# Order of the sync queue's feature and layer-1 weight loads against the layer-0 basis loads in `move_basis`

A Trainium2 kernel in raw Bass, reviewed for correctness before it was run.

## The reference

~~~python
import numpy as np
import jax
import jax.numpy as jnp
def _softmax(x, axis=-1):
    return jax.nn.softmax(x, axis=axis)
def _gelu(x):
    return jax.nn.gelu(x, approximate=True)
def _silu(x):
    return jax.nn.silu(x)
def _sigmoid(x):
    return jax.nn.sigmoid(x)
def _layernorm(x, axis=-1, eps=1e-05):
    m = jnp.mean(x, axis=axis, keepdims=True)
    v = jnp.var(x, axis=axis, keepdims=True)
    return (x - m) / jnp.sqrt(v + eps)
def _scatter_add(tgt, idx, src, axis=0):
    return tgt.at[idx].add(src)
def _segment_sum(src, seg, n):
    return jax.ops.segment_sum(src, seg, n)
kernel_name = 'mk_gnn_resnorm_d2_gnn_r8_237d4e'
def setup_inputs(seed: int=0):
    np.random.seed(seed)
    _w = jnp.asarray
    def _rec_inputs():
        import jax
        import jax.numpy as jnp
        _gk = jax.random.key(seed)
        x = -0.000202 + 1 * jax.random.normal(jax.random.fold_in(_gk, 1), (6250, 128), jnp.float32)
        src = jax.random.randint(jax.random.fold_in(_gk, 2), (100000,), 0, 6250, jnp.int32)
        dst = jnp.minimum((6250 * jax.random.uniform(jax.random.fold_in(_gk, 3), (100000,)) ** 2.0).astype(jnp.int32), 49999)
        _o = jnp.argsort(dst, stable=True)
        src = src[_o]
        dst = dst[_o]
        edge_attr_3 = -0.000451519 + 1.00018 * jax.random.normal(jax.random.fold_in(_gk, 12), (100000, 3), jnp.float32)
        edge_weight = jax.random.uniform(jax.random.fold_in(_gk, 13), (100000,), jnp.float32, 0.0, 5)
        return (x, src, dst, edge_attr_3, edge_weight)
    x, src, dst, edge_attr_3, edge_weight = _rec_inputs()
    def _L0_gnn_setup():
        import jax, jax.numpy as jnp
        import numpy as np
        N_NODES = 6250
        N_EDGES = 200000
        CHANNELS = 128
        EXPANSION = 50
        CUTOFF = 5.0
        LOG2 = 0.6931471805599453
        def shifted_softplus(x):
            return jax.nn.softplus(x) - LOG2
        def gaussian_smearing(r, cutoff=CUTOFF, n=EXPANSION):
            centers = jnp.linspace(0.0, cutoff, n, dtype=r.dtype)
            delta = centers[1] - centers[0]
            coef = 1.0 / (2.0 * delta * delta)
            d = r[:, None] - centers[None, :]
            return jnp.exp(-coef * d * d)
        key = jax.random.key(seed)
        ks = jax.random.split(key, 12)
        C, F = (CHANNELS, EXPANSION)
        def lin(k, fan_in, shape):
            bound = 1.0 / np.sqrt(fan_in)
            return jax.random.uniform(k, shape, jnp.float32, -bound, bound)
        return {'features': jax.random.normal(ks[0], (N_NODES, C), jnp.float32), 'edge_distances': jax.random.uniform(ks[1], (N_EDGES,), jnp.float32) * CUTOFF, 'W_lin': lin(ks[2], C, (C, C)), 'Wf1': lin(ks[3], F, (F, C)), 'bf1': lin(ks[4], F, (C,)), 'Wf2': lin(ks[5], C, (C, C)), 'bf2': lin(ks[6], C, (C,)), 'Wm1': lin(ks[7], C, (C, C)), 'bm1': lin(ks[8], C, (C,)), 'Wm2': lin(ks[9], C, (C, C)), 'bm2': lin(ks[10], C, (C,)), 'senders': jax.random.randint(ks[11], (N_EDGES,), 0, N_NODES, jnp.int32), 'receivers': jax.random.randint(jax.random.fold_in(key, 99), (N_EDGES,), 0, N_NODES, jnp.int32)}
    _L0_gnn_all = _L0_gnn_setup()
    _L0_gnn_in = {k: v for k, v in _L0_gnn_all.items() if k in ('W_lin', 'Wf1', 'bf1', 'Wf2', 'bf2', 'Wm1', 'bm1', 'Wm2', 'bm2')}
    del _L0_gnn_all
    def _L1_gnn_setup():
        import jax, jax.numpy as jnp
        import numpy as np
        N = 6250
        E = 100000
        MUL = 32
        NB = 8
        R_MAX = 1.0
        AVG = 16.0
        SQ3 = 3.0 ** 0.5
        def _radial_embedding(r):
            x = jnp.clip(r / R_MAX, 0.0, 1.0)
            centers = jnp.arange(NB, dtype=jnp.float32) / (NB - 1)
            sigma = 1.0 / (NB - 1)
            emb = jnp.exp(-0.5 * ((x[:, None] - centers[None, :]) / sigma) ** 2)
            emb = emb * NB ** 0.5 * (r <= R_MAX).astype(jnp.float32)[:, None]
            return emb
        key = jax.random.key(seed)
        k = jax.random.split(key, 12)
        inp = {'node_feats': jax.random.normal(k[0], (N, 4 * MUL), dtype=jnp.float32), 'edge_vec': jax.random.normal(k[1], (E, 3), dtype=jnp.float32), 'edge_length': jax.random.uniform(k[2], (E,), dtype=jnp.float32), 'senders': jax.random.randint(k[3], (E,), 0, N, dtype=jnp.int32), 'receivers': jax.random.randint(k[4], (E,), 0, N, dtype=jnp.int32), 'num_nodes': N, 'W_up0': jax.random.normal(k[5], (MUL, MUL), dtype=jnp.float32), 'W_up1': jax.random.normal(k[6], (MUL, MUL), dtype=jnp.float32), 'mlp_w0': jax.random.normal(k[7], (NB, 64), dtype=jnp.float32) / NB ** 0.5, 'mlp_b0': jnp.zeros((64,), dtype=jnp.float32), 'mlp_w1': jax.random.normal(k[8], (64, 64), dtype=jnp.float32) / 8.0, 'mlp_b1': jnp.zeros((64,), dtype=jnp.float32), 'mlp_w2': jax.random.normal(k[9], (64, 4 * MUL), dtype=jnp.float32) / 8.0, 'mlp_b2': jnp.zeros((4 * MUL,), dtype=jnp.float32), 'W_out0': jax.random.normal(k[10], (2 * MUL, MUL), dtype=jnp.float32), 'W_out1': jax.random.normal(k[11], (2 * MUL, MUL), dtype=jnp.float32)}
        return inp
    _L1_gnn_all = _L1_gnn_setup()
    _L1_gnn_in = {k: v for k, v in _L1_gnn_all.items() if k in ('W_up0', 'W_up1', 'mlp_w0', 'mlp_b0', 'mlp_w1', 'mlp_b1', 'mlp_w2', 'mlp_b2', 'W_out0', 'W_out1')}
    del _L1_gnn_all
    return {'x': x, 'src': src, 'dst': dst, 'edge_attr_3': edge_attr_3, 'edge_weight': edge_weight, 'L0_gnn_W_lin': _L0_gnn_in['W_lin'], 'L0_gnn_Wf1': _L0_gnn_in['Wf1'], 'L0_gnn_bf1': _L0_gnn_in['bf1'], 'L0_gnn_Wf2': _L0_gnn_in['Wf2'], 'L0_gnn_bf2': _L0_gnn_in['bf2'], 'L0_gnn_Wm1': _L0_gnn_in['Wm1'], 'L0_gnn_bm1': _L0_gnn_in['bm1'], 'L0_gnn_Wm2': _L0_gnn_in['Wm2'], 'L0_gnn_bm2': _L0_gnn_in['bm2'], 'L1_gnn_W_up0': _L1_gnn_in['W_up0'], 'L1_gnn_W_up1': _L1_gnn_in['W_up1'], 'L1_gnn_mlp_w0': _L1_gnn_in['mlp_w0'], 'L1_gnn_mlp_b0': _L1_gnn_in['mlp_b0'], 'L1_gnn_mlp_w1': _L1_gnn_in['mlp_w1'], 'L1_gnn_mlp_b1': _L1_gnn_in['mlp_b1'], 'L1_gnn_mlp_w2': _L1_gnn_in['mlp_w2'], 'L1_gnn_mlp_b2': _L1_gnn_in['mlp_b2'], 'L1_gnn_W_out0': _L1_gnn_in['W_out0'], 'L1_gnn_W_out1': _L1_gnn_in['W_out1']}
def reference(x, src, dst, edge_attr_3, edge_weight, L0_gnn_W_lin, L0_gnn_Wf1, L0_gnn_bf1, L0_gnn_Wf2, L0_gnn_bf2, L0_gnn_Wm1, L0_gnn_bm1, L0_gnn_Wm2, L0_gnn_bm2, L1_gnn_W_up0, L1_gnn_W_up1, L1_gnn_mlp_w0, L1_gnn_mlp_b0, L1_gnn_mlp_w1, L1_gnn_mlp_b1, L1_gnn_mlp_w2, L1_gnn_mlp_b2, L1_gnn_W_out0, L1_gnn_W_out1):
    import jax
    import jax.numpy as jnp
    def _L0_gnn_ref(features, edge_distances, W_lin, Wf1, bf1, Wf2, bf2, Wm1, bm1, Wm2, bm2, senders, receivers):
        import jax, jax.numpy as jnp
        import numpy as np
        N_NODES = 6250
        N_EDGES = 200000
        CHANNELS = 128
        EXPANSION = 50
        CUTOFF = 5.0
        LOG2 = 0.6931471805599453
        def shifted_softplus(x):
            return jax.nn.softplus(x) - LOG2
        def gaussian_smearing(r, cutoff=CUTOFF, n=EXPANSION):
            centers = jnp.linspace(0.0, cutoff, n, dtype=r.dtype)
            delta = centers[1] - centers[0]
            coef = 1.0 / (2.0 * delta * delta)
            d = r[:, None] - centers[None, :]
            return jnp.exp(-coef * d * d)
        h = features @ W_lin.T
        basis = gaussian_smearing(edge_distances)
        ef = shifted_softplus(basis @ Wf1 + bf1) @ Wf2 + bf2
        messages = h[senders] * ef
        agg = jax.ops.segment_sum(messages, receivers, num_segments=N_NODES)
        return shifted_softplus(agg @ Wm1 + bm1) @ Wm2 + bm2
    def _L1_gnn_ref(node_feats, edge_vec, edge_length, senders, receivers, num_nodes, W_up0, W_up1, mlp_w0, mlp_b0, mlp_w1, mlp_b1, mlp_w2, mlp_b2, W_out0, W_out1):
        import jax, jax.numpy as jnp
        import numpy as np
        N = 6250
        E = 100000
        MUL = 32
        NB = 8
        R_MAX = 1.0
        AVG = 16.0
        SQ3 = 3.0 ** 0.5
        def _radial_embedding(r):
            x = jnp.clip(r / R_MAX, 0.0, 1.0)
            centers = jnp.arange(NB, dtype=jnp.float32) / (NB - 1)
            sigma = 1.0 / (NB - 1)
            emb = jnp.exp(-0.5 * ((x[:, None] - centers[None, :]) / sigma) ** 2)
            emb = emb * NB ** 0.5 * (r <= R_MAX).astype(jnp.float32)[:, None]
            return emb
        f32 = jnp.float32
        rhat = edge_vec / (jnp.linalg.norm(edge_vec, axis=-1, keepdims=True) + 1e-12)
        Y1 = SQ3 * rhat
        emb = _radial_embedding(edge_length)
        h = jax.nn.silu(emb @ mlp_w0 + mlp_b0)
        h = jax.nn.silu(h @ mlp_w1 + mlp_b1)
        w = (h @ mlp_w2 + mlp_b2).reshape(-1, 4, MUL)
        s = node_feats[:, :MUL]
        v = node_feats[:, MUL:].reshape(-1, MUL, 3)
        xs = s @ W_up0 / f32(MUL) ** 0.5
        xv = jnp.einsum('nmc,mk->nkc', v, W_up1) / f32(MUL) ** 0.5
        ss = xs[senders]
        vv = xv[senders]
        m0 = w[:, 0] * ss
        m1 = w[:, 1][:, :, None] * ss[:, :, None] * Y1[:, None, :]
        m2 = w[:, 2][:, :, None] * vv
        m3 = w[:, 3] * (jnp.einsum('emc,ec->em', vv, Y1) / SQ3)
        mid_s = jnp.concatenate([m0, m3], axis=1)
        mid_v = jnp.concatenate([m1, m2], axis=1)
        msg_s = jax.ops.segment_sum(mid_s, receivers, num_segments=num_nodes)
        msg_v = jax.ops.segment_sum(mid_v, receivers, num_segments=num_nodes)
        out_s = msg_s @ W_out0 / f32(2 * MUL) ** 0.5
        out_v = jnp.einsum('nmc,mk->nkc', msg_v, W_out1) / f32(2 * MUL) ** 0.5
        out = jnp.concatenate([out_s, out_v.reshape(-1, 3 * MUL)], axis=1)
        return out / max(AVG, 1e-08)
    x = _layernorm(x + _L0_gnn_ref(x, edge_weight, L0_gnn_W_lin, L0_gnn_Wf1, L0_gnn_bf1, L0_gnn_Wf2, L0_gnn_bf2, L0_gnn_Wm1, L0_gnn_bm1, L0_gnn_Wm2, L0_gnn_bm2, src, dst), axis=-1)
    x = _layernorm(x + _L1_gnn_ref(x, edge_attr_3, edge_weight, src, dst, 6250, L1_gnn_W_up0, L1_gnn_W_up1, L1_gnn_mlp_w0, L1_gnn_mlp_b0, L1_gnn_mlp_w1, L1_gnn_mlp_b1, L1_gnn_mlp_w2, L1_gnn_mlp_b2, L1_gnn_W_out0, L1_gnn_W_out1), axis=-1)
    return x
_drawn_inputs = setup_inputs
def setup_inputs(seed=0):
    import zlib
    import numpy as np
    out = dict(_drawn_inputs(seed))
    spreads = {'L1_gnn_mlp_b0': (0.0, 0.8), 'L1_gnn_mlp_b1': (0.0, 0.645), 'L1_gnn_mlp_b2': (0.0, 0.331)}
    factors = {'L0_gnn_Wf1': 4.781,
     'L0_gnn_bf1': 5.941,
     'L0_gnn_Wf2': 3.679,
     'L0_gnn_bf2': 2.755,
     'L0_gnn_bm1': 3.297}
    for name, (base, spread) in spreads.items():
        noise = np.random.default_rng([zlib.crc32(name.encode()), seed]).standard_normal(out[name].shape)
        drawn = base * np.exp(spread * noise) if base else spread * noise
        out[name] = jnp.asarray(drawn.astype(out[name].dtype))
    for name, factor in factors.items():
        out[name] = (out[name] * factor).astype(out[name].dtype)
    return out
~~~

## The kernel before

This version passed the check below.

Parts that the change does not touch are left out, as marked.

~~~python
from contextlib import ExitStack
import math
import numpy as np
import concourse.bass as bass
from concourse import mybir
F32 = mybir.dt.float32
BF16 = mybir.dt.bfloat16
I32 = mybir.dt.int32
I16 = mybir.dt.int16
ALU = mybir.AluOpType
ACT = mybir.ActivationFunctionType
AXES = mybir.AxisListType
P = 128
HALF_CHUNKS = 4
HALF = HALF_CHUNKS * P
SLOTS = 4
PAIR = 2 * HALF
WINDOW = 128
UNIT_TILES = 4
LN_EPS = 1e-5
EXP_CAP = 40.0
RADIAL, CUTOFF = 50, 5.0
BESSEL = 8
MUL = 32
HIDDEN = 64
AVG_DEGREE = 16.0
SPREAD = 64
ROWS = RADIAL + BESSEL
FAR = 64.0
# ... lines 30 to 33 left out
class Counter:
    def __init__(self, eng=None, it=0):
        self.eng, self.it, self.known = eng, it, {}
    def value(self, scale, offset):
        if self.eng is None:
            return offset
        if (scale, offset) not in self.known:
            self.known[scale, offset] = self.eng.snap(self.it * scale + offset)
        return self.known[scale, offset]
class Half:
    def __init__(self, rel, count, counter=None):
        self.rel, self.count, self.counter = rel, count, counter or Counter()
        self.slot, self.pair_slot, self.parity = rel % SLOTS, rel // 2 % 2, rel % 2
    def real(self):
        return self.counter.eng is not None or 0 <= self.rel < self.count
    def before(self, k):
        return Half(self.rel - k, self.count, self.counter)
    def number(self, scale=1, plus=0):
        return self.counter.value(SLOTS * scale, self.rel * scale + plus)
    def upto(self, back=0):
        return self.counter.value(SLOTS, self.rel + 1 - back)
    def pair_upto(self, back=0):
        return self.counter.value(SLOTS // 2, self.rel // 2 + 1 - back)
    def pair(self):
        return self.counter.value(SLOTS // 2, self.rel // 2)
    def uses(self, scale, back=0):
        return self.counter.value(scale, (self.rel // SLOTS + 1 - back) * scale)
def wait(eng, sem, value):
    if not isinstance(value, int) or value > 0:
        eng.wait_ge(sem, value)
def for_halves(eng, iterations, step, behind):
    count = iterations * SLOTS
    peeled = min(2, iterations)
    for n in range(peeled * SLOTS):
        step(Half(n, count))
    if iterations > peeled:
        with eng.Fori(peeled, iterations) as it:
            counter = Counter(eng, it)
            for s in range(SLOTS):
                step(Half(s, count, counter))
    for n in range(count, count + behind):
        step(Half(n, count))
class Unit:
    def __init__(self, rel, tiles, rows, counter=None):
        self.rel, self.tiles, self.rows, self.counter = rel, tiles, rows, counter or Counter()
        self.slot = rel % 2
        self.cols = tiles * P if rows == P else rows
    def upto(self, back=0):
        return self.counter.value(2, self.rel + 1 - back)
    def uses(self, scale, back=0):
        return self.counter.value(scale, (self.rel // 2 + 1 - back) * scale)
    def tile(self, scale=1, plus=0):
        return self.counter.value(2 * UNIT_TILES * scale, self.rel * UNIT_TILES * scale + plus)
def fixed_unit(number, nodes):
    if number < 0 or number * UNIT_TILES * P >= nodes:
# ... lines 89 to 92 left out
    return Unit(number, tiles, min(P, left))
def for_units(eng, nodes, step, behind):
    whole = nodes // (UNIT_TILES * P) // 2
    units = -(-nodes // (UNIT_TILES * P))
# ... lines 97 to 99 left out
    if whole > peeled:
        with eng.Fori(peeled, whole) as it:
            counter = Counter(eng, it)
            for s in range(2):
                step(lambda k: Unit(s - k, UNIT_TILES, P, counter))
    for n in range(2 * whole, units + behind):
        step(lambda k: fixed_unit(n - k, nodes))
def each_unit(eng, nodes, step):
    def own(back):
        if back(0) is not None:
            step(back(0))
    for_units(eng, nodes, own, 0)
def build(nc, x, src, dst, edge_attr, edge_weight, W_lin, Wf1, bf1, Wf2, bf2, Wm1, bm1, Wm2, bm2,
          W_up0, W_up1, mlp_w0, mlp_b0, mlp_w1, mlp_b1, mlp_w2, mlp_b2, W_out0, W_out1, out, ctx):
# ... lines 114 to 123 left out
    all_windows = width // WINDOW
    assert chans == P and pairs <= P and all_windows % 2 == 0
    def sb(name, shape, dt=F32):
        return ctx.enter_context(nc.sbuf_tensor(name, shape, dt))
    def sem(name):
        return ctx.enter_context(nc.semaphore(name))
    def sems(name, n):
        return [sem(f"{name}{i}") for i in range(n)]
    h_dram = nc.dram_tensor("h_table", (nodes, P), F32).ap()
    v_dram = nc.dram_tensor("up_table", (nodes, P), F32).ap()
    near_dram = nc.dram_tensor("near_lengths", (halves, HALF), F32).ap()
    emb_dram = nc.dram_tensor("radial_embedding", (pairs, 2 * BESSEL, HALF), F32).ap()
# ... lines 136 to 166 left out
    srcT = sb("srcT", [P, pairs, pair_chunks])
    dstT = sb("dstT", [P, pairs, pair_chunks])
    relT = sb("relT", [P, pairs, pair_chunks])
    dirT = sb("dirT", [P, pairs, pair_chunks, 3])
    bases = sb("bases", [1, halves], I32)
    wt_rows = sb("wt_rows", [pairs, PAIR])
    all_chunks = pairs * pair_chunks
    attr = scratch[0:pairs, 0:3 * PAIR]
    squares = scratch[:, 3 * PAIR:3 * PAIR + 3 * all_chunks]
    norm = scratch[:, 3 * PAIR + 3 * all_chunks:3 * PAIR + 4 * all_chunks]
    assert 3 * PAIR + 4 * all_chunks <= width
    sent = sb("sent", [P, SLOTS, HALF_CHUNKS, P])
    picks = sb("picks", [P, 2, 2 * HALF_CHUNKS], I32)
    basis = sb("basis", [P, 2, HALF])
    soft = sb("soft", [P, 2, HALF])
    hid = sb("hid", [P, 2, HALF])
    src_i = sb("src_i", [pairs, PAIR], I32)
    dst_i = sb("dst_i", [pairs, PAIR], I32)
    msg = sb("msg", [P, 2, HALF_CHUNKS, 2 * P + MUL])
    dots = sb("dots", [P, 2, HALF_CHUNKS, 3, MUL])
    dot = sb("dot", [P, 2, HALF_CHUNKS, MUL])
    onehot = sb("onehot", [P, 2, HALF_CHUNKS, WINDOW])
    emb_in = sb("emb_in", [2 * BESSEL, 2, HALF])
    h1 = sb("h1", [P, 2, HALF])
    h2 = sb("h2", [P, 2, HALF])
    msg_flat = msg[:, :, :, :].rearrange("p a b c -> p (a b c)")
    src_f, rel2 = msg_flat[0:pairs, 0:PAIR], msg_flat[0:pairs, PAIR:2 * PAIR]
    rel_f = rel2.rearrange("g (a b) -> g a b", b=HALF)
    def rows_of(like):
        return like[0:pairs, :, :].rearrange("p a b -> p (a b)")
    fits, beyond = rows_of(h1), rows_of(h2)
    unit_in = sb("unit_in", [P, 2, UNIT_TILES, P])
    unit_T = sb("unit_T", [P, 2, UNIT_TILES * P])
    unit_out = sb("unit_out", [P, 2, UNIT_TILES, P])
    stage = sent[:, :, :, :].rearrange("p (s k) j c -> p s k (j c)", k=2)
    stats = sb("stats", [P, 2, UNIT_TILES, 6])
    all_stats = sb("all_stats", [P, tiles, 6])
    moments = sb("moments", [P, 3, tiles])
    rstd = sb("rstd", [P, tiles])
    bank = [ctx.enter_context(nc.psum_tensor(f"bank{i}", [P, HALF], F32)) for i in range(8)]
    quads = [b[:, :].rearrange("p (j c) -> p j c", j=4) for b in bank]
    filtA = [bank[i] for i in (0, 1, 6, 7)]
    filtB = quads[2:4]
    winps = bank[4:6]
    s_const = sem("s_const")
    s_ident = sem("s_ident")
    s_measuring = sem("s_measuring")
    s_gathering = sem("s_gathering")
    s_pool = sem("s_pool")
    d_rows = sems("d_rows", 4)
    s_near, d_near = sem("s_near"), sem("d_near")
    d_wlin, d_weights, d_bias = sem("d_wlin"), sem("d_weights"), sem("d_bias")
    d_x, d_bases, d_up = sem("d_x"), sem("d_bases"), sem("d_up")
    d_bparts = sem("d_bparts")
    s_blocks = sem("s_blocks")
    s_dve = sem("s_dve")
    s_own = sem("s_own")
    s_wT, s_wTc = sem("s_wT"), sem("s_wTc")
    s_turn, s_turned = sem("s_turn"), sem("s_turned")
    s_act = sem("s_act")
    s_weights = sem("s_weights")
    s_flag, s_fits = sem("s_flag"), sem("s_fits")
    d_emb = sems("d_emb", 2)
    s_norm = sem("s_norm")
    def unit_sems(phase):
        by_dma = {k: sems(f"{phase}_{k}", 2) for k in ("loaded", "stored")}
        return by_dma | {k: sem(f"{phase}_{k}") for k in
                         ("normed", "turned", "copied", "product", "ready")}
    def dense_sems(phase):
        return {k: sem(f"{phase}_{k}") for k in
                ("staged", "first", "capped", "soft_e", "soft_l", "hidden", "second", "added", "stats")}
    table0, table1 = unit_sems("tab0"), unit_sems("tab1")
    dense0, dense1 = dense_sems("den0"), dense_sems("den1")
    s_var, s_rstd = sems("s_var", 2), sems("s_rstd", 2)
    s_out = sems("s_out", 2)
    s_ynorm = sem("s_ynorm")
    s_zeroed = sem("s_zeroed")
    def edge_sems(layer):
        by_dma = {"r_in": sems(f"L{layer}_r_in", 2), "landed": sems(f"L{layer}_landed", SLOTS)}
        own = (("squared", "basis", "capped", "exped", "logged", "soft"),
               ("act1", "filt2", "act2", "dots", "scaled", "dot"))[layer]
        return by_dma | {k: sem(f"L{layer}_{k}") for k in
                         ("picked", "filt1", "filt", "msg", "window", "added") + own}
    L0, L1 = edge_sems(0), edge_sems(1)
    every = [{k: sems(f"every{n}_{k}", 2) for k in ("onehot", "window", "added")} for n in range(2)]
    block = ctx.enter_context(nc.Block())
    def at(start, size):
        return slice(start, start + size) if isinstance(start, int) else bass.ds(start, size)
    def by_chunk(tile_T, h):
        return tile_T[:, :, :].rearrange("p a b -> p (a b)")[:, at(h.number(HALF_CHUNKS), HALF_CHUNKS)]
    @block.gpsimd
    def _(pool):
        g = nc.gpsimd
        g.memset(ident[:], 0.0).then_inc(s_pool, 1)
        pool.wait_ge(s_pool, 1)
        g.affine_select(out=ident[:], in_=ident[:], compare_op=ALU.not_equal, fill=1.0, base=0,
                        pattern=[[-1, P]], channel_multiplier=1).then_inc(s_ident, 1)
        made = [0]
        def constant(ins):
            made[0] += 1
            ins.then_inc(s_const, 1)
            pool.wait_ge(s_const, made[0])
        pool.wait_ge(s_ident, 1)
        constant(g.memset(ones[:], 1.0))
        constant(g.memset(ones_bf[:], 1.0))
        constant(g.memset(eps[:], LN_EPS))
        constant(g.memset(half_const[:], 0.5))
        constant(g.memset(basis[:], 0.0))
        for part in (neg_centers[0:SPREAD, :], neg_centers[SPREAD:P, :]):
            constant(g.iota(part, [[0, 1]], base=0, channel_multiplier=1,
                            allow_small_or_imprecise_dtypes=True))
        for row, n in ((iota, WINDOW), (windows_iota, all_windows * WINDOW)):
            constant(g.iota(row[:], [[1, n]], base=0, channel_multiplier=0,
                            allow_small_or_imprecise_dtypes=True))
        pool.dma_start(bases[:], dst.rearrange("(a n e) -> a n e", a=1, e=HALF)[:, :, 0],
                     allow_slow_non_contiguous=True)\
            .then_inc(d_bases, 16)
        for s in range(2):
            pool.dma_start(Wf1_sb[s * SPREAD:s * SPREAD + RADIAL, :], Wf1).then_inc(d_weights, 16)
        for w_sb, w in ((Wf2_sb, Wf2), (Wm1_sb, Wm1), (Wm2_sb, Wm2)):
            pool.dma_start(w_sb[:], w).then_inc(d_weights, 16)
        pool.dma_start(bf1_c, bf1.rearrange("(p a) -> p a", a=1)).then_inc(d_bias, 16)
        pool.dma_start(bm1_c, bm1.rearrange("(p a) -> p a", a=1)).then_inc(d_bias, 16)
        for s in range(2):
            pool.dma_start(b0_c[s * HIDDEN:(s + 1) * HIDDEN, :],
                         mlp_b0.rearrange("(p a) -> p a", a=1)).then_inc(d_bias, 16)
            pool.dma_start(b1_c[s * HIDDEN:(s + 1) * HIDDEN, :],
                         mlp_b1.rearrange("(p a) -> p a", a=1)).then_inc(d_bias, 16)
        for i, b in enumerate((bf2, bm2, mlp_b2)):
            pool.dma_start(brow[:, i, :], b.rearrange("(a c) -> a c", a=1)).then_inc(d_bias, 16)
        def table_stored(sm):
            for s in range(2):
                pool.wait_ge(sm["stored"][s], 16 * (last_unit // 2 + (s <= last_unit % 2)))
        def gather(sm, table):
            def step(h):
                if h.parity == 0:
                    wait(pool, sm["picked"], h.pair_upto())
                wait(pool, sm["msg"], h.upto(SLOTS))
                pool.sem_inc(s_gathering, 1)
                for j in range(HALF_CHUNKS):
                    pick = picks[:, h.pair_slot, (h.parity) * HALF_CHUNKS + j:
                                 (h.parity) * HALF_CHUNKS + j + 1]
                    pool.indirect_dma_start(sent[:, h.slot, j, :], None, table,
                                            bass.IndirectOffsetOnAxis(pick, 0))\
                        .then_inc(sm["landed"][h.slot], 16)
            for_halves(pool, iterations, step, 0)
        table_stored(table0)
        gather(L0, h_dram)
        pool.wait_ge(dense0["first"], last_unit + 1)
        pool.wait_ge(s_norm, 3)
        g.memset(sums[:, :, :], 0.0).then_inc(s_zeroed, 1)
        table_stored(table1)
        gather(L1, v_dram)
    @block.sync
    def _(sp):
        sp.dma_start(src_i[:], src.rearrange("(g e) -> g e", e=PAIR)).then_inc(d_rows[0], 16)
        sp.dma_start(W_lin_sb[:], W_lin).then_inc(d_wlin, 16)
        def load_x(u):
            wait(sp, table0["turned"], u.upto(2))
            rows = x[at(u.tile(P), u.cols), :]
            sp.dma_start(unit_in[0:u.rows, u.slot, 0:u.tiles, :],
                         rows.rearrange("(t p) c -> p t c", p=u.rows))\
                .then_inc(table0["loaded"][u.slot], 16)
        each_unit(sp, nodes, load_x)
        sp.wait_ge(s_near, 1)
        sp.dma_start(near_dram.rearrange("(g a) e -> g (a e)", a=2), wt_rows[:]).then_inc(d_near, 16)
        sp.wait_ge(s_weights, 1)
        for part in range(3):
            sp.dma_start(bias3[part:part + 1, :, :], bparts[:, part, :])\
                .then_inc(d_bparts, 16)
        wt_halves = edge_weight.rearrange("(n e) -> n e", e=HALF)
        whole = nodes // P
        pieces = 4
        assert whole % pieces == 0
        def load_features(piece):
            n = whole // pieces
            some = slice(piece * n, (piece + 1) * n)
            rows = x[some.start * P:some.stop * P, :].rearrange("(t p) c -> p t c", p=P)
            sp.dma_start(x_sb[:, some, :], rows).then_inc(d_x, 16)
            if piece == 0 and nodes % P:
                sp.dma_start(x_sb[0:nodes % P, whole, :], x[whole * P:nodes, :]).then_inc(d_x, 16)
        def load_layer1_weights():
            sp.wait_ge(s_blocks, 1)
            for s in range(2):
                sp.dma_start(w0_sb[s * BESSEL:(s + 1) * BESSEL, s * HIDDEN:(s + 1) * HIDDEN], mlp_w0)\
                    .then_inc(d_up, 16)
                sp.dma_start(w1_sb[s * HIDDEN:(s + 1) * HIDDEN, s * HIDDEN:(s + 1) * HIDDEN], mlp_w1)\
                    .then_inc(d_up, 16)
                sp.dma_start(w2_sb[s * HIDDEN:(s + 1) * HIDDEN, :], mlp_w2).then_inc(d_up, 16)
            sp.dma_start(W_up_sb[0:MUL, 0:MUL], W_up0).then_inc(d_up, 16)
            for c in range(3):
                cs = slice(MUL * (c + 1), MUL * (c + 2))
                sp.dma_start(W_up_sb[MUL + c:P:3, cs], W_up1).then_inc(d_up, 16)
                sp.dma_start(W_out_in[cs, 0, :], W_out1[MUL:2 * MUL, :]).then_inc(d_up, 16)
                sp.dma_start(W_out_in[cs, 1, :], W_out1[0:MUL, :]).then_inc(d_up, 16)
            sp.dma_start(W_out_in[0:MUL, 0, :], W_out0[0:MUL, :]).then_inc(d_up, 16)
            sp.dma_start(W_out_in[0:MUL, 1, :], W_out0[MUL:2 * MUL, :]).then_inc(d_up, 16)
        def move_basis(h):
            if h.parity:
                return
            if h.counter.eng is None and h.pair() < pieces:
                load_features(h.pair())
                if h.pair() == 2:
                    load_layer1_weights()
            g = h.pair_slot
            b = h.before(2)
            pair_b = b.pair()
            read, stored = h.upto(3), h.uses(32, 1)
            if h.real():
                wait(sp, d_emb[g], stored)
                wait(sp, L0["filt1"], read)
                for s in range(2):
                    first = s * SPREAD
                    sp.dma_start(basis[first:first + RADIAL, g, :],
                                 wt_halves[at(h.number(1, s), 1), :].broadcast_to([RADIAL, HALF]))\
                        .then_inc(L0["r_in"][g], 16)
                    sp.dma_start(basis[first + RADIAL:first + ROWS, g, :],
                                 near_dram[at(h.number(1, s), 1), :].broadcast_to([BESSEL, HALF]))\
                        .then_inc(L0["r_in"][g], 16)
            if b.real():
                g = b.pair_slot
                wait(sp, L0["basis"], b.pair_upto())
                for s in range(2):
                    sp.dma_start(emb_dram[at(pair_b, 1), s * BESSEL:(s + 1) * BESSEL, :]
                                 .rearrange("a k e -> (a k) e"),
                                 basis[s * SPREAD + RADIAL:s * SPREAD + ROWS, g, :])\
                        .then_inc(d_emb[g], 16)
        sp.wait_ge(s_const, 9)
        sp.wait_ge(d_near, 16)
        for_halves(sp, iterations, move_basis, 2)
        def load_embedding(h):
            if h.parity:
                return
            g = h.pair_slot
            wait(sp, L1["filt1"], h.pair_upto(2))
            sp.dma_start(emb_in[:, g, :], emb_dram[at(h.pair(), 1), :, :].rearrange("a k e -> (a k) e"))\
                .then_inc(L1["r_in"][g], 16)
        for s in range(2):
            sp.wait_ge(d_emb[s], 32 * iterations)
        for_halves(sp, iterations, load_embedding, 0)
        def store_out(u):
            wait(sp, s_ynorm, u.upto())
            rows = out[at(u.tile(P), u.cols), :]
            sp.dma_start(rows.rearrange("(t p) c -> p t c", p=u.rows),
                         unit_out[0:u.rows, u.slot, 0:u.tiles, :]).then_inc(s_out[u.slot], 16)
        each_unit(sp, nodes, store_out)
        for s in range(2):
            sp.wait_ge(s_out[s], 16 * (last_unit // 2 + (s <= last_unit % 2)))
    @block.scalar
    def _(act):
        a = nc.scalar
        act.dma_start(dst_i[:], dst.rearrange("(g e) -> g e", e=PAIR)).then_inc(d_rows[1], 16)
        act.dma_start(attr, edge_attr.rearrange("(g e) c -> g (e c)", e=PAIR)).then_inc(d_rows[3], 16)
        act.dma_start(wt_rows[:], edge_weight.rearrange("(g e) -> g e", e=PAIR))\
            .then_inc(d_rows[2], 16)
        act.wait_ge(s_wT, 1)
        a.activation(W_linT[:], bank[6][:, 0:P], ACT.Copy).then_inc(s_wTc, 1)
        def copy_tables(sm, table, scale):
            def step(back):
                u, b = back(0), back(2)
                if u is not None:
                    wait(act, sm["turned"], u.upto())
                    wait(act, sm["product"], u.upto(2))
                    a.activation(unit_T[:, u.slot, 0:u.cols], bank[u.slot][:, 0:u.cols], ACT.Copy)\
                        .then_inc(sm["copied"], 1)
                if b is not None:
                    wait(act, sm["product"], b.upto())
                    wait(act, sm["stored"][b.slot], b.uses(16, 1))
                    rows_b = unit_out[0:b.rows, b.slot, 0:b.tiles, :]
                    a.activation(rows_b, quads[2 + b.slot][0:b.rows, 0:b.tiles, :], ACT.Copy,
                                 scale=scale).then_inc(sm["ready"], 1)
                    wait(act, sm["ready"], b.upto())
                    rows = table[at(b.tile(P), b.cols), :].rearrange("(t p) c -> p t c", p=b.rows)
                    act.dma_start(rows, rows_b).then_inc(sm["stored"][b.slot], 16)
            for_units(act, nodes, step, 2)
        copy_tables(table0, h_dram, 1.0)
        act.wait_ge(s_norm, 1)
        a.activation(norm, norm, ACT.Sqrt).then_inc(s_norm, 1)
        a.preload_act_table_set("natural_log_exp_and_others")
        def pick(sm, h):
            for s in range(2):
                wait(act, sm["landed"][h.slot + s], h.uses(64, 1))
            cols2 = srcT[:, :, :].rearrange("p a b -> p (a b)")[:, at(h.number(HALF_CHUNKS), 2 * HALF_CHUNKS)]
            a.activation(picks[:, h.pair_slot, :], cols2, ACT.Copy)\
                .then_inc(sm["picked"], 1)
        def make_basis(h):
            g = h.pair_slot
            used = slice(0, SPREAD + ROWS)
            rows = basis[used, g, :]
            wait(act, L0["r_in"][g], h.uses(64))
            a.activation(rows, rows, ACT.Square, bias=neg_centers[used, :])\
                .then_inc(L0["squared"], 1)
            wait(act, L0["squared"], h.pair_upto())
            a.activation(rows, rows, ACT.Exp, scale=exp_scale[used, :], bias=exp_bias[used, :])\
                .then_inc(L0["basis"], 1)
        def soft_log(sm, parity, n, cols_n, use):
            wait(act, sm["capped"], use)
            tile_ = soft[:, parity, 0:cols_n]
            a.activation(tile_, tile_, ACT.Exp).then_inc(sm[n[0]], 1)
            wait(act, sm[n[0]], use)
            a.activation(tile_, tile_, ACT.Ln, scale=0.5, bias=half_const[:, :])\
                .then_inc(sm[n[1]], 1)
        def layer0(h):
            if h.parity == 0 and h.real():
                pick(L0, h)
                make_basis(h)
            b = h.before(2)
            if b.real():
                soft_log(L0, b.parity, ("exped", "logged"), HALF, b.upto())
        act.wait_ge(s_turned, 2)
        act.wait_ge(s_weights, 1)
        for_halves(act, iterations, layer0, 2)
        def dense_log(u):
            soft_log(dense0, u.slot, ("soft_e", "soft_l"), u.cols, u.upto())
        each_unit(act, nodes, dense_log)
        def root(i):
            act.wait_ge(s_var[i], last_unit + 2)
            a.activation(rstd[:], moments[:, 1, :], ACT.Sqrt, bias=eps[:, :]).then_inc(s_rstd[i], 1)
        root(0)
        copy_tables(table1, v_dram, 1.0 / math.sqrt(MUL))
        def layer1(h):
            if h.parity == 0 and h.real():
                pick(L1, h)
                g = h.pair_slot
                wait(act, L1["filt1"], h.pair_upto())
                wait(act, L1["filt2"], h.pair_upto(2))
                a.activation(h1[:, g, :], bank[0][:], ACT.Silu, bias=b0_c).then_inc(L1["act1"], 1)
            if h.parity == 1:
                b = h.before(1)
                if b.real():
                    g = b.pair_slot
                    wait(act, L1["filt2"], b.pair_upto())
                    wait(act, L1["filt"], b.upto(3))
                    a.activation(h2[:, g, :], bank[1][:], ACT.Silu, bias=b1_c)\
                        .then_inc(L1["act2"], 1)
        for_halves(act, iterations, layer1, 0)
        def stage_sums(u):
            wait(act, dense1["second"], u.upto(2))
            n = u.cols
            a.activation(stage[:, u.slot, :, 0:n], sums[:, :, at(u.tile(P), n)], ACT.Copy)\
                .then_inc(dense1["staged"], 1)
        act.wait_ge(L1["added"], halves)
        each_unit(act, nodes, stage_sums)
        root(1)
    @block.tensor
    def _(pe):
        t_ = nc.tensor
        pe.wait_ge(s_ident, 1)
        pe.wait_ge(d_wlin, 16)
        t_.transpose(bank[6][:, 0:P], W_lin_sb[:], ident[:]).then_inc(s_wT, 1)
        turns = [0]
        def turn_rows(rows):
            if turns[0] >= 2:
                pe.wait_ge(s_turned, turns[0] - 1)
            for j, r in enumerate(rows):
                last = t_.transpose(quads[6 + turns[0] % 2][:, j, 0:pairs], r,
                                    ident[0:pairs, 0:pairs])
            last.then_inc(s_turn, 1)
            turns[0] += 1
        def turn_all(tile_rows):
            for j in range(0, pair_chunks, 4):
                turn_rows([tile_rows[:, (j + i) * P:(j + i + 1) * P] for i in range(4)])
        pe.wait_ge(s_wTc, 1)
        pe.wait_ge(s_dve, 1)
        turn_all(src_f)
        pe.wait_ge(s_dve, 2)
        turn_all(dst_f[:, :])
        pe.wait_ge(d_rows[3], 16)
        for c in range(3):
            turn_rows([attr[:, j * P * 3 + c:((j + 1) * P - 1) * 3 + c + 1:3] for j in range(4)])
            turn_rows([attr[:, j * P * 3 + c:((j + 1) * P - 1) * 3 + c + 1:3] for j in range(4, 8)])
        pe.wait_ge(s_dve, 3)
        turn_all(rel2)
        def turn_unit(sm, u):
            if sm is table0:
                wait(pe, sm["loaded"][u.slot], u.uses(16))
            else:
                wait(pe, sm["normed"], u.upto())
            wait(pe, sm["copied"], u.upto(2))
            for t in range(u.tiles):
                last = t_.transpose(bank[u.slot][:, t * P:t * P + u.rows],
                                    unit_in[0:u.rows, u.slot, t, :], ident[0:u.rows, 0:u.rows])
            last.then_inc(sm["turned"], 1)
        def product_unit(sm, u, weight):
            wait(pe, sm["copied"], u.upto())
            wait(pe, sm["ready"], u.upto(2))
            for t in range(u.tiles):
                last = t_.matmul(quads[2 + u.slot][0:u.rows, t, :],
                                 unit_T[:, u.slot, t * P:t * P + u.rows], weight[:],
                                 start=True, stop=True)
            last.then_inc(sm["product"], 1)
        def tables(sm, weight):
            def step(back):
                if back(0) is not None:
                    turn_unit(sm, back(0))
                if back(1) is not None:
                    product_unit(sm, back(1), weight)
            for_units(pe, nodes, step, 1)
        tables(table0, W_linT)
        pe.wait_ge(s_fits, 1)
        pe.wait_ge(s_const, 1)
        pe.wait_ge(s_turned, 12)
        t_.matmul(bank[6][0:1, 0:1], fits_row[:], ones[0:pairs, :], start=True, stop=True)\
            .then_inc(s_flag, 1)
        def products(out_bank, n_tiles, rows, lhs, weight, which):
            for j in range(n_tiles):
                t_.matmul(out_bank[0:rows, j, :], lhs(j), weight, start=(j == 0), stop=False,
                          skip_group_check=True)
            return t_.matmul(out_bank[0:rows, 0:n_tiles, :], ones_bf[:, 0:rows],
                             bias3[:, which:which + 1, :].broadcast_to([3, n_tiles, P]),
                             start=False, stop=True, skip_group_check=True)
        def window_sums(sm, h, outputs):
            p = h.parity
            wait(pe, sm["msg"], h.upto())
            b = h.before(2)
            wait(pe, sm["added"], b.upto())
            ps = winps[p][:, :].rearrange("p (k n) -> p k n", n=WINDOW)
            for k in range(outputs):
                for j in range(HALF_CHUNKS):
                    last = t_.matmul(ps[:, k, :], msg[:, p, j, k * P:(k + 1) * P],
                                     onehot[:, p, j, :], start=(j == 0),
                                     stop=(j == HALF_CHUNKS - 1))
            last.then_inc(sm["window"], 1)
        def every_window(sm, ev, h, outputs):
            p = h.parity
            first = h.number(all_windows // 2)
            with pe.Fori(1, all_windows // 2 + 1) as i:
                use = pe.snap(i + first)
# ... lines 595 to 651 left out
        def layer1(h):
            if h.parity == 0 and h.real():
                hidden1(h)
            b = h.before(1)
            if h.parity == 1 and b.real():
                second1(b)
            b = h.before(3)
# ... lines 659 to 684 left out
        def dense_first(u):
            n = u.cols
            wait(pe, dense0["hidden"], u.upto(2))
            t_.matmul(filtA[u.slot][:, 0:n], Wm1_sb[:], sums[:, 0, at(u.tile(P), n)],
# ... lines 689 to 695 left out
        def dense(back):
            if back(0) is not None:
                dense_first(back(0))
            if back(2) is not None:
                dense_second(back(2))
        pe.wait_ge(L0["added"], halves)
# ... lines 702 to 722 left out
    def _(dve):
# ... lines 724 to 873 left out
        def loop_layer(step, lag):
# ... lines 875 to 890 left out
            if iterations > peeled:
                with dve.Fori(peeled, iterations) as it:
                    counter = Counter(dve, it)
                    values = load_bases(counter.value(SLOTS, -lag), SLOTS)
                    steps_of([Half(s, count, counter) for s in range(SLOTS)], 0, values)
            values = load_bases(count - lag, lag)
            steps_of([Half(n, count) for n in range(count, count + lag)], 0, values)
# ... lines 898 to 960 left out
        def norm_stats(sm, u, moved):
            rows = slice(0, u.rows)
            here = x_sb[rows, at(u.tile(), u.tiles), :]
# ... lines 964 to 967 left out
            for t in range(u.tiles):
                last = v.bn_stats(stats[rows, u.slot, t, :],
                                  x_sb[rows, at(u.tile(1, t), 1), :].rearrange("p a c -> p (a c)"))
            last.then_inc(sm["stats"], 1)
            wait(dve, sm["stats"], u.upto())
            v.tensor_scalar(all_stats[rows, at(u.tile(), u.tiles), :], stats[rows, u.slot, 0:u.tiles],
                            1.0, None, ALU.mult).then_inc(moved, 1)
        def dense(back):
            u = back(0)
            if u is not None:
                n = u.cols
                wait(dve, dense0["hidden"], u.upto(2))
# ... lines 980 to 982 left out
            u = back(1)
            if u is not None:
                n = u.cols
                wait(dve, dense0["soft_l"], u.upto())
                wait(dve, dense0["second"], u.upto(2))
                v.scalar_tensor_tensor(out=hid[:, u.slot, 0:n], in0=filtA[u.slot][:, 0:n],
                                       scalar=bm1_s, in1=soft[:, u.slot, 0:n], op0=ALU.add,
                                       op1=ALU.max).then_inc(dense0["hidden"], 1)
            if back(3) is not None:
                wait(dve, dense0["second"], back(3).upto())
                norm_stats(dense0, back(3), s_var[0])
# ... lines 994 to 1020 left out
        def normalise(u, target, t):
            rows = slice(0, u.rows)
            col = u.tile(1, t)
# ... lines 1024 to 1027 left out
        def norm_rows(u):
# ... lines 1029 to 1034 left out
            v.tensor_scalar(x_sb[rows, at(u.tile(), u.tiles), :],
# ... lines 1036 to 1058 left out
def kernel(**inputs):
# ... lines 1060 to 1078 left out
    args = [nc.dram_tensor(f"in_{k}", a.shape, mybir.dt.from_np(a.dtype), kind="ExternalInput").ap()
            for k, a in arrays.items()]
    args.append(nc.dram_tensor("out", x.shape, F32, kind="ExternalOutput").ap())
# ... lines 1082 to 1086 left out
~~~

## The change

During the first pairs of layer 0 the sync queue also brings in `x_sb` in four pieces and the layer-1 weights. The change puts these bulk loads behind the small basis loads and embedding stores of the same step. It starts them one pair later, so that the first `basis` rows are not queued behind features. The layer-1 weights follow the final feature piece.

~~~diff
--- before.py
+++ after.py
@@ -363,12 +363,8 @@
             sp.dma_start(W_out_in[0:MUL, 1, :], W_out0[MUL:2 * MUL, :]).then_inc(d_up, 16)
         def move_basis(h):
             if h.parity:
                 return
-            if h.counter.eng is None and h.pair() < pieces:
-                load_features(h.pair())
-                if h.pair() == 2:
-                    load_layer1_weights()
             g = h.pair_slot
             b = h.before(2)
             pair_b = b.pair()
             read, stored = h.upto(3), h.uses(32, 1)
@@ -390,8 +386,12 @@
                     sp.dma_start(emb_dram[at(pair_b, 1), s * BESSEL:(s + 1) * BESSEL, :]
                                  .rearrange("a k e -> (a k) e"),
                                  basis[s * SPREAD + RADIAL:s * SPREAD + ROWS, g, :])\
                         .then_inc(d_emb[g], 16)
+            if h.counter.eng is None and 0 < h.pair() <= pieces:
+                load_features(h.pair() - 1)
+                if h.pair() == pieces:
+                    load_layer1_weights()
         sp.wait_ge(s_const, 9)
         sp.wait_ge(d_near, 16)
         for_halves(sp, iterations, move_basis, 2)
         def load_embedding(h):
~~~

## The check

The check is the build for the chip, then a run in the instruction-level simulator with its race detector on. The run must end, and the outputs must be finite and agree with the reference within bounds. The ways it can end:

A. it passes
B. a data race: two accesses to the same memory (SBUF, PSUM or DRAM) that nothing orders, a PSUM bank conflict among them
C. a semaphore race: a wait that different increments can meet, or an increment or clear that is not ordered with a wait and can change what the wait sees
D. deadlock or hang: instructions wait on each other for ever, whether the build finds the cycle, the simulator stops, or the run times out
E. NaN or inf turns up in an output or on the way
F. wrong values: finite, but they differ from the reference by more than the check allows
G. a read of memory that was never written or still holds another tile's data, or an access out of bounds
H. the build refuses the kernel: no space, an operand or instruction that the hardware rules do not allow, or a check of the builder such as low-precision accumulation
I. the chip stops the program with an error

## The review, before the run

**Least trusted place: the new guard in `move_basis`.** The line is `if h.counter.eng is None and 0 < h.pair() <= pieces:` with `pieces = 4`. It must fire for pairs 1, 2, 3 and 4. The old guard, `h.pair() < pieces`, needed pairs 0 to 3.

Which pairs have `counter.eng is None` is set by `for_halves`. It peels `peeled = min(2, iterations)` iterations of `SLOTS = 4` halves, so n = 0..7. `pair()` without an engine is `rel // 2`, so the even halves 0, 2, 4, 6 give pairs 0, 1, 2, 3.

The next halves come from `Half(s, count, counter)` inside `eng.Fori(peeled, iterations)`, where `counter.eng` is the engine. The guard is therefore false for them, and pair 4 is run only there. The step is traced once for the loop body, with a register value as the pair number.

The tail runs `range(count, count + behind)` with `behind = 2`. The 100000 edges must be padded for the `e=PAIR` rearranges, and 98 pairs of 1024 make 196 halves and 49 iterations. The tail halves are then 196 and 197, and the even one is pair 98, which is not `<= 4`.

The calls actually emitted:
- pair 0: none
- pair 1: `load_features(0)`
- pair 2: `load_features(1)`
- pair 3: `load_features(2)`
- pair 4, unpeeled: nothing, so `load_features(3)` and `load_layer1_weights()` are never emitted

**Semaphore counts.** `whole = 6250 // 128 = 48`, so a piece is 12 tiles and the remainder is 106 rows. `d_x` should receive 4 piece DMAs plus 1 remainder DMA, 5 × 16 = 80. It now receives 4 × 16 = 64.

`d_up` should receive 6 (w0, w1, w2 twice) + 1 (`W_up0`) + 9 (three per `c`) + 2 (`W_out0`) = 18 DMAs, 288. It now receives 0.

The waits on these two semaphores are in parts not shown. The earlier version passed with the race detector on, so the readers of `x_sb`, `W_up_sb`, `w0_sb`, `w1_sb`, `w2_sb` and `W_out_in` very likely wait for the full counts. No other visible code raises `d_x` or `d_up`, so those waits can never be met.

**How it spreads.** If the vector engine stops before the layer-0 statistics, `s_var[0]` stays short. Then `act.wait_ge(s_var[i], last_unit + 2)` in `root(0)` never passes, and ACT never starts `copy_tables(table1, ...)`. The pool queue stops in `table_stored(table1)`. The sync queue stops in `load_embedding` once `wait(sp, L1["filt1"], h.pair_upto(2))` becomes positive. If a `d_up` wait comes first, the same queues stop for lack of layer-1 weights.

**Other suspicions, closed:**
- Basis traffic: the DMAs on `basis`, the `d_emb`, `L0["filt1"]` and `L0["basis"]` waits and their arguments are unchanged. `r_in` still gets 4 × 16 = 64 per pair, matching `h.uses(64)`.
- `g` is rebound inside `if b.real()`, but the moved block does not use it.
- Early overwrite of `x_sb`: the three surviving loads start later than before, still after `d_near`, so no new overlap with earlier users appears.
- The remainder load stays tied to `piece == 0` and is still emitted, at pair 1.
- `s_blocks` loses its visible sync wait; an unwaited increment blocks nobody.
- Indices, shapes, dtypes and arithmetic of emitted instructions are unchanged, and no PSUM bank is touched.
- Missing data read as NaN or as never written would need a reader without a wait. The reader's wait stops it first.

Chances: A 2%, B 1%, C 1%, D 91%, E 1%, F 1%, G 2%, H 1%, I 0%.

Forecast: D.

## The result

The version deadlocked.

~~~text
DeadlockException: Deadlock detected!
simulate(): machine quiescent with 59 timeline(s) still parked — deadlock:
  core 0 I-1995: parked on DeviceAcquire { device: Engine { engine: PE, component: WAIT_STAGE }, role: OTHER, parts: DeviceParts { mask: 65535, mode: 0 } }
  core 0 I-1995: parked on SemWait { wait: SyncWait { sync_type: semaphore, id: 155, ant_name: Some("den0_hidden"), wait_mode: sem_ge_imm, wait_value: Some(1), wait_reg: None }, receive_overhead_ns: 29 }
  core 0 I-1997: parked on DeviceAcquire { device: Engine { engine: PE, component: WAIT_STAGE }, role: OTHER, parts: DeviceParts { mask: 65535, mode: 0 } }
  core 0 I-1998: parked on DeviceAcquire { device: Engine { engine: PE, component: WAIT_STAGE }, role: OTHER, parts: DeviceParts { mask: 65535, mode: 0 } }
  core 0 I-1999: parked on DeviceAcquire { device: Engine { engine: PE, component: WAIT_STAGE }, role: OTHER, parts: DeviceParts { mask: 65535, mode: 0 } }
  core 0 I-2000: parked on DeviceAcquire { device: Engine { engine: PE, component: WAIT_STAGE }, role: OTHER, parts: DeviceParts { mask: 65535, mode: 0 } }
  core 0 I-2001: parked on DeviceAcquire { device: Engine { engine: PE, component: WAIT_STAGE }, role: OTHER, parts: DeviceParts { mask: 65535, mode: 0 } }
  core 0 I-2003: parked on DeviceAcquire { device: Engine { engine: PE, component: WAIT_STAGE }, role: OTHER, parts: DeviceParts { mask: 65535, mode: 0 } }
  core 0 I-2005: parked on DeviceAcquire { device: Engine { engine: PE, component: WAIT_STAGE }, role: OTHER, parts: DeviceParts { mask: 65535, mode: 0 } }
  core 0 I-2007: parked on DeviceAcquire { device: Engine { engine: PE, component: ISSUE_QUEUE }, role: OTHER, parts: DeviceParts { mask: 65535, mode: 0 } }
  core 0 I-2007: parked on DeviceAcquire { device: Engine { engine: PE, component: SEQ }, role: OTHER, parts: DeviceParts { mask: 65535, mode: 0 } }
  core 0 I-285: parked on SemWait { wait: SyncWait { sync_type: semaphore, id: 151, ant_name: Some("den0_first"), wait_mode: sem_ge_imm, wait_value: Some(13), wait_reg: None }, receive_overhead_ns: 8 }
  core 0 I-4178: parked on SemWait { wait: SyncWait { sync_type: semaphore, id: 116, ant_name: Some("d_up"), wait_mode: sem_ge_imm, wait_value: Some(288), wait_reg: None }, receive_overhead_ns: 7 }
  core 0 I-4179: parked on DeviceAcquire { device: Engine { engine: DVE, component: WAIT_STAGE }, role: OTHER, parts: DeviceParts { mask: 65535, mode: 0 } }
  core 0 I-4180: parked on DeviceAcquire { device: Engine { engine: DVE, component: WAIT_STAGE }, role: OTHER, parts: DeviceParts { mask: 65535, mode: 0 } }
[cut]
~~~

## The repair

A later version passed the same check. Against the failing version:

~~~diff
--- before.py
+++ after.py
@@ -381,21 +381,21 @@
                         .then_inc(L0["r_in"][g], 16)
             if b.real():
                 g = b.pair_slot
                 wait(sp, L0["basis"], b.pair_upto())
                 for s in range(2):
                     sp.dma_start(emb_dram[at(pair_b, 1), s * BESSEL:(s + 1) * BESSEL, :]
                                  .rearrange("a k e -> (a k) e"),
                                  basis[s * SPREAD + RADIAL:s * SPREAD + ROWS, g, :])\
                         .then_inc(d_emb[g], 16)
-            if h.counter.eng is None and 0 < h.pair() <= pieces:
-                load_features(h.pair() - 1)
-                if h.pair() == pieces:
+            if h.counter.eng is None and h.pair() < pieces:
+                load_features(h.pair())
+                if h.pair() == pieces - 1:
                     load_layer1_weights()
         sp.wait_ge(s_const, 9)
         sp.wait_ge(d_near, 16)
         for_halves(sp, iterations, move_basis, 2)
         def load_embedding(h):
             if h.parity:
                 return
             g = h.pair_slot
             wait(sp, L1["filt1"], h.pair_upto(2))
~~~

## Why

The fault is that two conditions do not meet. The new guard is `if h.counter.eng is None and 0 < h.pair() <= pieces:` with `pieces = 4`, so it needs pairs 1 to 4. `for_halves` runs without an engine counter only in its peeled trips and its tail. `peeled = min(2, iterations)` with `SLOTS = 4` gives halves 0 to 7, and the even ones are pairs 0, 1, 2 and 3.

Pair 4 first occurs inside `with eng.Fori(peeled, iterations) as it:`, where `h.counter.eng` is set and the guard is false. The tail begins at half `count`. With 100000 edges padded to 98 pairs (the padding is in lines left out), that is pair 98, above `pieces`. Only with `iterations == 2` would the tail itself be pair 4.

So `load_features(3)` and `load_layer1_weights()` are never emitted. Counting the DMAs in `load_layer1_weights` gives 6 + 1 + 9 + 2 = 18, worth 18 × 16 = 288 on `d_up`. None is issued. By the same count `d_x` gets 64 of 80.

The only visible code that raises `d_up` is `load_layer1_weights`, called from `move_basis` on the sync queue, and that queue goes through all of `move_basis` without issuing these DMAs. The report's I-4178 is parked on `d_up` with wait value 288. Its own line names no engine, but I-4179 and I-4180 behind it are parked on the DVE wait stage, so it is almost certainly the vector engine.

The rest of the report follows from that. On PE, `pe.wait_ge(L0["added"], halves)` comes before the dense phase, so the layer-0 edge work had finished. PE then waits for `den0_hidden` to reach 1. The vector engine raises it in its own `dense`, and it has not done so once, so it stands before that point. Since `dense_first` does not finish its 13 units, the pool queue stays at `pool.wait_ge(dense0["first"], last_unit + 1)`, the report's I-285 with value 13. This is a chain ending in an increment that does not exist, not a cycle.

The repair changes three lines, and they belong together. The guard becomes `h.pair() < pieces`, which the peeled pairs 0 to 3 meet exactly. `load_features(h.pair())` drops the shift by one, without which pair 0 would ask for piece -1. `if h.pair() == pieces - 1:` puts the weights at pair 3; left at `pieces`, it would still never be true. The pieces then give `d_x` 80 and the weights give `d_up` 288.

This is a cure: the missing transfers are issued again, and no wait is loosened. The block keeps its new place behind the basis loads and embedding stores. That version passed, so the move itself is not the fault.

Beyond its coming after the layer-0 edge work and before the first increment of `den0_hidden`, the evidence does not settle where the `d_up` wait stands in the vector program, as those lines are left out. Nor does it show whether a wait on `d_x` would have stopped the run later: the printed part of the report shows none, and the report is cut.

## On a chip

The fault would do harm on a chip too: the program would contain no DMA that raises `d_up` to 288, so the wait could never be met. The hang page of the Trainium skill ("Debugging Trainium Hangs") lists unsatisfiable semaphore waits as a cause of hangs, and says that an execute that outlives its time limit returns `NRT_TIMEOUT` or status 1204. No chip run is shown.

## The review in hindsight

The review was right, in cause and letter. The deciding step was to list the pairs for which `counter.eng` is `None` (0 to 3, then 98 in the tail) and compare them with the pairs the guard wants (1 to 4). Counting 18 DMAs then gave the 288 that the tool printed.

One flaw is in how the stall spreads. The review wrote that the pool queue "stops in `table_stored(table1)`" and that ACT's wait in `root(0)` never passes, which places ACT there. In the pool code, `pool.wait_ge(dense0["first"], last_unit + 1)` comes before `table_stored(table1)`, and the report shows the pool held there. Likewise `each_unit(act, nodes, dense_log)` precedes `root(0)`, and the `capped` increments it waits for come, as far as the printed lines show, from the stalled vector engine; the part of the report that is printed does not show ACT. Placing each queue's waits in code order would have shown both. The forecast did not depend on it.

The review left open whether `d_x` or `d_up` would stop the run first; the lines that decide this are left out.

## What to carry to other kernels

When work is attached to the peeled trips of a partly unrolled loop, list the trip numbers that are really unrolled and compare them with the guard at both ends. A shift by one can push the last item into the rolled body, where a build-time condition drops it without an error. After moving or renumbering such a guard, recount the increments on every semaphore that the guarded DMAs raise, against the full value waited for.
